# A change to a kernel

A Trainium2 kernel in Tile for eight cores. Each change is traced through the code before it is run; then its result is given, and at the end why.

## The inputs

From the reference program:

~~~python
kernel_name = 'mk_flamingo_gated_d1_seqx_r8_b5b1f0'
~~~

The reference program's inputs, by name, type and shape, before any split over the cores:

~~~text
x: bfloat16 [16, 128, 128]
ctx_1024: bfloat16 [16, 128, 128]
g_xattn: bfloat16 [1]
g_ffn: bfloat16 [1]
L0_xattn_Wq: bfloat16 [128, 128]
L0_xattn_bq: bfloat16 [128]
L0_xattn_qk_b: bfloat16 [128]
L0_xattn_Wv: bfloat16 [128, 128]
L0_xattn_bv: bfloat16 [128]
L0_ffn_Wqkv: bfloat16 [6, 128, 3072]
L0_ffn_q_scale: bfloat16 [6, 64]
L0_ffn_k_scale: bfloat16 [6, 64]
L0_ffn_Wo: bfloat16 [6, 1024, 128]
L0_ffn_ln_g: bfloat16 [6, 128]
L0_ffn_ln_b: bfloat16 [6, 128]
L0_ffn_W1: bfloat16 [6, 128, 682]
L0_ffn_b1: bfloat16 [6, 682]
L0_ffn_W2: bfloat16 [6, 341, 128]
L0_ffn_b2: bfloat16 [6, 128]
~~~

## The kernel

This version passes the check below.

~~~python
import numpy as np
import ml_dtypes
import concourse.bass as bass
from concourse import mybir
F = mybir.dt.float32
B = mybir.dt.bfloat16
AF = mybir.ActivationFunctionType
OP = mybir.AluOpType
AX = mybir.AxisListType
NL, H, T, C = 6, 16, 128, 128
INNER, DI = 1024, 341
LN2 = 0.6931471805599453
ISC = float(1.0 / np.sqrt(128 / 16))
def input_shard_spec():
    ax = ("core_a", "core_b", "hbm")
    return {"x": (ax, None, None), "ctx_1024": (ax, None, None)}
def _tables():
    f = np.arange(32, dtype=np.float64)
    inv_freq = 1.0 / 10000.0 ** (2 * f / 64)
    t = np.arange(T, dtype=np.float64)
    ang = inv_freq[:, None] * t[None, :]
    base = (2 * f + 0.4 * 64) / (1.4 * 64)
    sc = base[:, None] ** ((t[None, :] - 64) / 16.0)
    cos, sin = np.cos(ang), np.sin(ang)
    cq, sq, ck, sk = 8 * cos * sc, 8 * sin * sc, cos / sc, sin / sc
    tab = np.stack([cq, ck, sq, sk], 1)
    tab = np.tile(tab, (4, 1, 1)).astype(np.float32)
    i = np.arange(T)
    ok = (i[None, :] >= i[:, None]) & (i[None, :] <= i[:, None] + 32)
    mask = np.where(ok, 0.0, -1e30).astype(np.float32)
    ident = np.eye(128, dtype=np.float32)
    cent = (np.eye(128) - 1.0 / 128).astype(np.float32)
    ones = np.full((128, 128), 1.0 / 128, np.float32)
    sel = np.zeros((128, 4), np.float32)
    sel[np.arange(128), np.arange(128) // 32] = 1
    cb = np.concatenate([ident, cent, ones, sel, mask], 1).astype(ml_dtypes.bfloat16)
    return tab, cb, ident
HOP = {"pe": {"pe": 0.0, "dve": 0.20, "act": 0.20, "pool": 0.20}, "dve": {"pe": 0.17, "dve": 0.13, "act": 0.15, "pool": 0.155}}
HOP["act"] = {"pe": 0.18, "dve": 0.15, "act": 0.145, "pool": 0.155}
HOP["pool"] = {"pe": 0.18, "dve": 0.15, "act": 0.15, "pool": 0.13}
TBL = 1.28
def pe(cols, n=1):
    return cols / 1945.0
def vps(n):
    return 0.065 + 0.00104 * n
def vbf(n):
    return 0.065 + 0.00052 * n
def ac(n):
    return 0.06 + 0.000833 * n
def po_(n):
    return 0.115 + 0.00195 * n
TB = {"LDG": -2.01, "R": 1.57, "S": 0.95, "T": 1.06, "X": 1.69, "XA": -0.5, "XF": 2.22, "av": 0.17, "ex": 2.99, "exF": 3.55, "exa": -4.08, "exb": -0.28, "fin": -3.27, "fl": 4.66, "flag": 6.24, "flagi": -1.43, "flags": 1.89, "ge": 5.21, "h": -3.01, "hb": 0.18, "hh": -1.34, "kr": 1.72, "ln": -2.17, "lnF": 2.06, "lna": 0.01, "lnb": 0.02, "lnc": 2.6, "ltab": 1.28, "mine": -0.53, "mk": -6.31, "mx": -4.61, "o": -0.76, "oT": 2.41, "p": 3.37, "pT": 2.1, "pc": 0.44, "pf": 6.26, "pln": 5.95, "pm": 0.02, "pn": 2.64, "pox": -1.64, "pqs": -4.48, "proj": -1.28, "pt": 0.54, "ptp": -7.92, "pv": 3.17, "pvF": 1.42, "qk": -3.37, "qks": -0.08, "qr": -2.8, "qv": 7.68, "qvT": 2.91, "qvb": -4.7, "rc": 5.37, "rs": -4.77, "sq": -1.24, "sqF": 1.05, "ss": 4.76, "st": 0.19, "sx": 5.35, "t": 3.84, "tT": -3.69, "tg": 4.68, "tge": -1.66, "tr": 1.99, "v": -3.61, "va": -4.11, "wo": -0.12, "wqvT": 1.39, "wqvTc": -0.58, "x1T": 0.61, "x1b": 4.93, "xgF": 4.72, "xn": 2.77, "xnF": 0.52, "xsA": -2.29, "xsAb": -0.22, "xsAt": 0.37, "xsFb": 2.16, "xsFt": 1.6, "y": 0.97, "y2b": 1.85, "yx": -4.48}
PEN = {"XA.act": -0.29, "XA.dve": -0.56, "XF.act": 1.13, "XF.dve": -0.72, "kr.dve": 0.56, "kr.pool": 0.32, "mine.act": -0.55, "mine.dve": -0.33, "oT.act": -0.59, "oT.dve": -0.32, "p.dve": 0.38, "p.pool": 0.88, "qk.act": -0.56, "qk.dve": 0.17, "qvT.act": 0.79, "qvT.dve": -0.18, "rot.dve": 0.76, "rot.pool": -0.39, "rs.dve": -0.64, "rs.pool": -0.18, "sq.act": 0.32, "sq.dve": -0.3, "sq.pool": 1.1, "va.act": 0.66, "va.dve": 0.04, "xgF.dve": 0.14, "xgF.pool": -0.01, "xsAb.act": 0.97, "xsAb.dve": 0.36, "xsAt.act": -0.34, "xsAt.dve": 0.12, "xsFb.act": 0.13, "xsFb.dve": 1.19, "xsFt.act": -0.06, "xsFt.dve": 0.49}
class Op:
    __slots__ = ("eng", "fn", "deps", "table", "alloc", "bias", "idx", "bl", "succ", "start", "end", "on", "uses", "name", "rel", "key", "pen", "seq")
class Sched:
    def __init__(self, banks=7):
        self.ops, self.lastw, self.readers = [], {}, {}
        self.banks = banks
        self.tiles = {}
        self.avail = {}
    def op(self, name, eng, reads, writes, fn, table=None, alloc=None, bias=0.0):
        o = Op()
        o.name, o.eng, o.fn, o.table, o.alloc, o.bias = name, eng, fn, table, alloc, bias
        o.deps, o.succ, o.idx = {}, [], len(self.ops)
        o.key = name.rstrip("0123456789")
        o.bias += TB.get(o.key, 0.0)
        o.pen = {e: PEN.get(o.key + "." + e, 0.0) for e in eng}
        o.rel = max([self.avail.get(r, 0.0) for r in reads], default=0.0)
        for r in reads:
            if r in self.lastw:
                o.deps[self.lastw[r].idx] = 1
            self.readers.setdefault(r, []).append(o)
        for w in writes:
            for q in self.readers.get(w, []):
                if q is not o:
                    o.deps[q.idx] = 1
            if w in self.lastw:
                o.deps[self.lastw[w].idx] = 1
            self.lastw[w] = o
            self.readers[w] = []
        o.uses = [r for r in list(reads) + list(writes) if r in self.tiles or r == alloc]
        if alloc is not None:
            self.tiles[alloc] = [0, None]
            o.uses = list(dict.fromkeys(o.uses + [alloc]))
        o.uses = list(dict.fromkeys(o.uses))
        for t in o.uses:
            self.tiles[t][0] += 1
        o.deps = list(o.deps)
        self.ops.append(o)
        return o
    def run(self):
        ops = self.ops
        for o in ops:
            for d in o.deps:
                ops[d].succ.append(o)
        for o in reversed(ops):
            c = min(o.eng.values())
            o.bl = c + max([s.bl + 0.15 for s in o.succ], default=0.0)
        indeg = [len(o.deps) for o in ops]
        ready = [o for o in ops if not indeg[o.idx]]
        free = {"pe": 0.0, "dve": 0.0, "act": 0.0, "pool": 0.0}
        bank_free = {i: 0.0 for i in range(self.banks)}
        left = {t: v[0] for t, v in self.tiles.items()}
        where, lastuse, last = {}, {}, {}
        seen, nseq, users, bank_by = {}, {}, {}, {}
        tstate, pending = "e", 0
        order = []
        n = len(ops)
        done = 0
        self.busy = {k: 0.0 for k in free}
        while done < n:
            best = None
            cand = []
            for o in ready:
                if o.alloc is not None and not bank_free:
                    continue
                for e, c in o.eng.items():
                    if e == "act":
                        if o.table == "e" and tstate == "g":
                            continue
                        if o.table == "g" and tstate != "g":
                            continue
                    est = max(free[e], o.rel)
                    for t in o.uses:
                        u = last.get(t)
                        if u is not None and u[1] != e and u[0] + HOP[u[1]][e] > est:
                            est = u[0] + HOP[u[1]][e]
                    for d in o.deps:
                        q = ops[d]
                        t = q.end + HOP[q.on][e]
                        if t > est:
                            est = t
                    if o.alloc is not None:
                        t = min(bank_free.values())
                        if t > est:
                            est = t
                    cand.append((est, e, c, o))
            if not cand:
                raise RuntimeError("schedule stuck")
            per = {}
            for x in cand:
                k = x[3].idx
                if k not in per or x[0] + x[2] + x[3].pen[x[1]] < per[k][0] + per[k][2] + x[3].pen[per[k][1]]:
                    per[k] = x
            tmin = min(x[0] for x in per.values())
            pick = max((x for x in per.values() if x[0] <= tmin + 0.02), key=lambda x: (x[3].bl + x[3].bias, -x[3].idx))
            est, e, c, o = pick
            if o.table == "LDG":
                pending += 1
                c = TBL if tstate != "g" else 0.0
                o.uses = o.uses
                o.name = "LDG" if c else "NOP"
                tstate = "g"
            if e == "pe":
                need = {}
                for d in o.deps:
                    q = ops[d]
                    need[q.on] = max(need.get(q.on, 0), q.seq)
                if o.alloc is not None:
                    bb = min(bank_free, key=lambda i: bank_free[i])
                    for on, sq in bank_by.get(bb, ()):
                        need[on] = max(need.get(on, 0), sq)
                new = False
                for on, sq in need.items():
                    if on != "pe" and sq > seen.get(on, 0):
                        seen[on] = sq
                        new = True
                if new:
                    c += 0.1
            nseq[e] = nseq.get(e, 0) + 1
            o.seq = nseq[e]
            for t in o.uses:
                users.setdefault(t, {})[e] = o.seq
            o.start, o.end, o.on = est, est + c, e
            free[e] = o.end
            self.busy[e] += c
            if o.alloc is not None:
                b = min(bank_free, key=lambda i: bank_free[i])
                del bank_free[b]
                where[o.alloc] = b
                self.tiles[o.alloc][1] = b
                lastuse[o.alloc] = 0.0
            for t in o.uses:
                left[t] -= 1
                last[t] = (o.end, e)
                lastuse[t] = max(lastuse[t], o.end + HOP[e]["pe"])
                if left[t] == 0:
                    bank_free[where[t]] = lastuse[t]
                    bank_by[where[t]] = list(users[t].items())
            order.append(o)
            if o.table == "g":
                pending -= 1
                if pending == 0:
                    order.append("LDE")
                    free["act"] += TBL
                    self.busy["act"] += TBL
                    tstate = "e"
            ready.remove(o)
            for s in o.succ:
                indeg[s.idx] -= 1
                if not indeg[s.idx]:
                    ready.append(s)
            done += 1
        self.order = order
        return max(o.end for o in ops)
GRP = 2
MKR = "rr2"
BIAS1 = -6.44
AVAIL = {"x_tok": 2.7, "ctx": 3.0, "wqv": 3.3, "brow": 4.0, "gg": 5.0, "qsr": 7.0, "tab": 8.0, "wqkv0": 9.0, "maskt": 12, "lnr": 13, "b1r": 14, "w10": 15, "wo0": 13, "w20": 17}
for _l in range(1, NL):
    for _k, _n in enumerate(("wqkv", "wo", "w1", "w2")):
        AVAIL[f"{_n}{_l}"] = 17 + 7 * (_l - 1) + 3 + _k
def program(S, E, safe=False):
    def x_attn(b):
        n = f"{b}"
        o = S.op
        o("st6" + n, {"dve": 0.27}, ["x_tok"], ["mv" + n], lambda e: E.bn(b))
        o("lna" + n, {"act": 0.19}, ["mv" + n], ["lta" + n], lambda e: E.ln_a(b), table="e")
        o("exa" + n, {"act": 0.10}, ["lta" + n], ["rs" + n], lambda e: E.ex_a(b), table="e")
        o("xn0" + n, {"dve": 0.22}, ["rs" + n, "mv" + n, "x_tok"], ["xn0" + n], lambda e: E.xn0(b))
        p = "p_t" + n
        o("tr" + n, {"pe": pe(384, 3)}, ["xn0" + n, "x_tok", "ctx"], [p], lambda e: E.tr0(b), alloc=p)
        o("tT" + n, {"dve": 0.27}, [p], ["tT" + n], lambda e: E.tT(b))
        p2 = "p_q" + n
        o("qvb" + n, {"pe": pe(512, 4)}, ["brow", "mv" + n], [p2], lambda e: E.qvb(b), alloc=p2)
        o("qv" + n, {"pe": pe(384, 3)}, ["tT" + n, "wqvT"], [p2], lambda e: E.qv(b))
        o("qvT" + n, {"dve": 0.47, "act": 0.4}, [p2], ["qvT" + n], lambda e: E.qvT(b, e))
        p3 = "p_s" + n
        o("sx" + n, {"pe": pe(128)}, ["qvT" + n], [p3], lambda e: E.sx(b), alloc=p3)
        o("mx" + n, {"dve": 0.40}, [p3], ["nms" + n], lambda e: E.mx(b))
        o("ex" + n, {"act": 0.34}, [p3, "nms" + n], ["pe" + n], lambda e: E.exx(b), table="e")
        o("pn" + n, {"dve": 0.35}, ["pe" + n], ["pn" + n], lambda e: E.pn(b))
        p4 = "p_p" + n
        o("ptp" + n, {"pe": pe(128)}, ["pn" + n], [p4], lambda e: E.ptp(b), alloc=p4)
        o("pT" + n, {"dve": 0.13}, [p4], ["pT" + n], lambda e: E.pT(b))
        p5 = "p_o" + n
        o("pox" + n, {"pe": pe(128)}, ["pT" + n, "qvT" + n], [p5], lambda e: E.pox(b), alloc=p5)
        o("x1b" + n, {"dve": 0.26}, [p5, "tg", "tT" + n], ["x1b" + n], lambda e: E.x1b(b))
        o("x1T" + n, {"dve": 0.26}, [p5, "tg", "tT" + n], ["x1T" + n], lambda e: E.x1T(b))
        outer_norm(b)
    def front(b, l):
        n = f"{b}"
        o = S.op
        bi = BIAS1 if b else 0.0
        pu = f"_{l}_{n}"
        for g in range(4):
            G = f"{g}{n}"
            p = f"pqk{g}" + pu
            o("proj" + G, {"pe": pe(512, 16)}, ["xsAt" + n, "xsAb" + n, f"wqkv{l}"], [p], lambda e, g=g, p=p: E.proj(b, l, g, p), alloc=p, bias=bi)
            o("qk" + G, {"act": ac(512), "dve": vps(512)}, [p], ["qk" + G], lambda e, g=g, p=p: E.qk(b, g, p, e), bias=bi)
            o("sq" + G, {"dve": vbf(512), "pool": po_(512), "act": 0.53}, ["qk" + G], ["sq" + G], lambda e, g=g: E.sq(b, g, e), bias=bi)
        ng = E.grp
        for g0 in range(0, 4, ng):
            G = f"{g0}{n}"
            p2 = f"ss{g0}" + pu
            for g in range(g0, g0 + ng):
                o(f"ss{g}{n}", {"pe": 0.085}, [f"sq{g}{n}"], [p2], lambda e, g=g, p=p2: E.ss(b, g, p), alloc=p2 if g == g0 else None, bias=bi)
            o("fl" + G, {"dve": 0.08}, [p2], ["fl" + G], lambda e, g=g0, p=p2: E.fl(b, g, p), bias=bi)
            o("ln" + G, {"act": 0.11}, ["fl" + G], ["lt" + G], lambda e, g=g0: E.ln_c(b, g), table="e", bias=bi)
            o("ex" + G, {"act": 0.20}, ["lt" + G], ["rr" + G], lambda e, g=g0: E.ex_c(b, g), table="e", bias=bi)
        for hf in range(2):
            p = f"pv{hf}" + pu
            o(f"v{hf}" + n, {"pe": pe(512)}, ["xsAt" + n, "xsAb" + n, f"wqkv{l}"], [p], lambda e, h=hf, p=p: E.vproj(b, l, h, p), alloc=p, bias=bi)
            o(f"va{hf}" + n, {"act": ac(512), "dve": vps(512)}, [p], [f"va{l % 2}{hf}" + n], lambda e, h=hf, p=p: E.va(b, l, h, p, e), bias=bi)
        for g in range(4):
            G = f"{g}{n}"
            for c in range(2):
                o(f"rot{c}" + G, {"dve": vbf(512), "pool": po_(512)}, ["qk" + G, f"ltab{l}_{2 * c}", f"ltab{l}_{2 * c + 1}"], [f"rot{c}" + G], lambda e, g=g, c=c: E.rot(b, l, g, c, e), bias=bi)
            o("rs" + G, {"dve": vbf(512), "pool": po_(512)}, ["rot0" + G, "rot1" + G], ["rs" + G], lambda e, g=g: E.rsum(b, g, e), bias=bi)
        for g0 in range(0, 4, 2):
            p = f"R{g0}" + pu
            o(f"R{g0}{n}", {"pe": pe(512, 16)}, [f"rr{g0 - g0 % E.grp}{n}"], [p], lambda e, g=g0, p=p: E.R(b, g, p), alloc=p, bias=bi)
            for g in (g0, g0 + 1):
                G = f"{g}{n}"
                o("qr" + G, {"dve": vbf(512)}, [p, "rs" + G], ["qr" + G], lambda e, g=g, p=p: E.qr(b, g, p), bias=bi)
    def back(b, l):
        n = f"{b}"
        o = S.op
        bi = BIAS1 if b else 0.0
        pu = f"_{l}_{n}"
        if safe:
            for r in range(4):
                p = f"sm{r}" + pu
                o(f"sm{r}" + n, {"pe": 1.0}, [f"qr{g}{n}" for g in range(4)], [p], lambda e, r=r, p=p: E.smax(b, r, p), alloc=p)
                o(f"nm{r}" + n, {"dve": 1.0}, [p], [f"nm{r}" + n], lambda e, r=r, p=p: E.negmax(b, r, p))
        for r in range(4):
            p = f"st{r}" + pu
            o(f"mk{r}" + n, {"pe": pe(512)}, [f"{MKR}{n}", "maskt"], [p], lambda e, r=r, p=p: E.mask(p), alloc=p, bias=bi)
        sts = [f"st{r}" + pu for r in range(4)]
        for g in range(4):
            o(f"S{g}" + n, {"pe": pe(256, 8)}, [f"qr{g}{n}"], sts, lambda e, g=g: E.scores(b, g, sts, safe), bias=bi)
        if safe:
            for r in range(4):
                o(f"ms{r}" + n, {"pe": 1.0}, [f"nm{r}" + n], sts, lambda e, r=r: E.submax(b, r, sts[r]))
        for r in range(4):
            G = f"{r}{n}"
            p = f"st{r}" + pu
            o("pt" + G, {"act": ac(512)}, [p], ["pt" + G], lambda e, r=r, p=p: E.expo(b, r, p), table="e", bias=bi)
            p2 = f"po{r}" + pu
            o("av" + G, {"pe": pe(260, 4)}, ["pt" + G, f"va{l % 2}{r // 2}{n}"], [p2], lambda e, r=r, p=p2: E.av(b, l, r, p), alloc=p2, bias=bi)
            o("rc" + G, {"dve": 0.09}, [p2], ["rc" + G] + ([f"rcL{G}"] if l == NL - 1 else []), lambda e, r=r, p=p2: E.rc(b, l, r, p), bias=bi)
            o("o" + G, {"dve": vps(256)}, [p2, "rc" + G], ["o" + G], lambda e, r=r, p=p2: E.o(b, l, r, p), bias=bi)
            p3 = f"pot{r}" + pu
            o("T" + G, {"pe": pe(256, 2)}, ["o" + G], [p3], lambda e, r=r, p=p3: E.trans(b, r, p), alloc=p3, bias=bi)
            o("oT" + G, {"dve": 0.20, "act": ac(256)}, [p3], ["oT" + G], lambda e, r=r, p=p3: E.oT(b, r, p, e), bias=bi)
        py = "py" + pu
        o("yx" + n, {"pe": 0.135}, ["oT0" + n, "X" + n], [py], lambda e: E.yx(b, py), alloc=py, bias=bi)
        for r in range(4):
            o(f"wo{r}" + n, {"pe": pe(256, 2)}, [f"oT{r}" + n, f"wo{l}"], [py], lambda e, r=r: E.wo(b, l, r, py), bias=bi)
        cp = {"act": 0.17, "dve": 0.2}
        o("xsFt" + n, cp, [py], ["xsFt" + n], lambda e: E.xst(b, py, 0, e), bias=bi)
        o("xsFb" + n, cp, [py], ["xsFb" + n], lambda e: E.xsb(b, py, 0, e), bias=bi)
        o("XF" + n, cp, [py], ["X" + n], lambda e: E.xres(b, py, e), bias=bi - 3)
        pc = "pc" + pu
        o("pc" + n, {"pe": pe(128)}, ["xsFt" + n, "xsFb" + n], [pc], lambda e: E.pc(b, pc), alloc=pc, bias=bi)
        o("sqF" + n, {"act": 0.16}, [pc], ["sqF" + n], lambda e: E.sqF(b, pc), bias=bi)
        o("pvF" + n, {"pe": pe(128)}, ["sqF" + n], [pc], lambda e: E.pvF(b, pc), bias=bi)
        o("lnF" + n, {"act": 0.25}, [pc], ["ltF" + n], lambda e: E.lnF(b, pc), table="e", bias=bi)
        o("exF" + n, {"act": 0.20}, ["ltF" + n], ["rsF" + n], lambda e: E.exF(b), table="e", bias=bi)
        o("LDG", {"act": TBL}, ["rsF" + n], ["gtab" + n], None, table="LDG", bias=bi)
        o("xnF" + n, {"dve": 0.26}, [pc, "rsF" + n, "lnconst"], ["xnF" + n], lambda e: E.xnF(b, l, pc), bias=bi)
        ph = [f"ph{k}" + pu for k in range(2)]
        for k in (1, 0):
            o(f"hb{k}" + n, {"pe": pe(768, 6)}, ["b1r", "lnconst", f"w1{l}", "xsFt" + n], [ph[k]], lambda e, k=k: E.hbias(l, k, ph[k]), alloc=ph[k], bias=bi)
            o(f"h{k}" + n, {"pe": pe(384, 3)}, ["xnF" + n, f"w1{l}"], [ph[k]], lambda e, k=k: E.h(b, l, k, ph[k]), bias=bi)
        o("ge" + n, {"act": 0.37}, [ph[1], "gtab" + n], ["ge" + n], lambda e: E.ge(b, ph[1]), table="g", bias=bi + 5)
        o("hh" + n, {"dve": 0.47}, [ph[0], "ge" + n], ["hh" + n], lambda e: E.hh(b, ph[0]), bias=bi)
        p2 = "py2" + pu
        o("y2b" + n, {"pe": 0.27}, ["xnF" + n, "X" + n, "lnconst"], [p2], lambda e: E.y2b(b, l, p2), alloc=p2, bias=bi)
        o("y2" + n, {"pe": pe(384, 3)}, ["hh" + n, f"w2{l}"], [p2], lambda e: E.y2(b, l, p2), bias=bi)
        if l < NL - 1:
            o("xsAt" + n, cp, [p2], ["xsAt" + n], lambda e: E.xst(b, p2, 1, e), bias=bi)
            o("xsAb" + n, cp, [p2], ["xsAb" + n], lambda e: E.xsb(b, p2, 1, e), bias=bi)
            o("XA" + n, cp, [p2], ["X" + n], lambda e: E.xres(b, p2, e), bias=bi - 3)
        else:
            o("fin" + n, {"dve": 0.27}, [p2, "x1T" + n, "tg"], ["fin" + n], lambda e: E.fin(b, p2))
    def final(b):
        n = f"{b}"
        p = "pf" + n
        S.op("pf" + n, {"pe": pe(512)}, ["fin" + n], [p], lambda e: E.pf(b, p), alloc=p)
        S.op("mine" + n, {"act": 0.2, "dve": 0.2}, [p], ["mine" + n], lambda e: E.mine(b, p, e))
    def outer_norm(b):
        n = f"{b}"
        o = S.op
        p6 = "p_m" + n
        o("pm" + n, {"pe": pe(128)}, ["x1b" + n], [p6], lambda e: E.pm(b), alloc=p6)
        o("sq0" + n, {"act": 0.17}, [p6], ["sq0" + n], lambda e: E.sq0(b))
        o("pv0" + n, {"pe": pe(128)}, ["sq0" + n], [p6], lambda e: E.pv0(b))
        o("lnb" + n, {"act": 0.25}, [p6], ["ltb" + n], lambda e: E.ln_b(b), table="e")
        o("exb" + n, {"act": 0.20}, ["ltb" + n], ["rstd0" + n], lambda e: E.ex_b(b), table="e")
        o("xsA0" + n, {"dve": 0.40}, ["rstd0" + n, p6], ["xsAt" + n, "xsAb" + n], lambda e: E.xs0(b))
        o("X0" + n, {"dve": 0.20}, ["rstd0" + n, p6], ["X" + n], lambda e: E.X0(b))
    if safe:
        for b in range(2):
            outer_norm(b)
            for l in range(NL):
                front(b, l)
                back(b, l)
            final(b)
        return
    o = S.op
    S.avail.update(AVAIL)
    o("wqvT", {"pe": pe(256, 2)}, ["wqv"], ["p_w"], lambda e: E.pw(), alloc="p_w")
    o("wqvTc", {"dve": 0.2}, ["p_w"], ["wqvT"], lambda e: E.wqvTc())
    o("tge", {"act": 0.1}, ["gg"], ["tge"], lambda e: E.tge(), table="e")
    o("tg", {"dve": 0.4}, ["tge"], ["tg"], lambda e: E.tg())
    o("pqs", {"pe": pe(64)}, ["qsr"], ["p_qs"], lambda e: E.pqs(), alloc="p_qs")
    o("qks", {"dve": 0.1}, ["p_qs"], ["qks"], lambda e: E.qks())
    o("pln", {"pe": pe(64)}, ["lnr"], ["p_ln"], lambda e: E.pln(), alloc="p_ln")
    o("lnc", {"dve": 0.17}, ["p_ln"], ["lnconst"], lambda e: E.lnc())
    x_attn(0)
    x_attn(1)
    for l in range(NL):
        for k in range(4):
            o(f"ltab{l}", {"pool": 0.57}, ["qks", "tab"], [f"ltab{l}_{k}"], lambda e, l=l, k=k: E.ltab(l, k))
    for l in range(NL):
        for b in range(2):
            front(b, l)
        for b in range(2):
            back(b, l)
    for b in range(2):
        final(b)
    o("flag", {"dve": 0.75}, [f"rcL{r}{b}" for r in range(4) for b in range(2)], ["fok"], lambda e: E.flag(), bias=-100)
def kernel(tc, ins, outs):
    nc = tc.nc
    out = outs[0]
    tab_np, cb_np, id_np = _tables()
    tab_d = nc.inline_tensor(tab_np.reshape(128, 512), name="ropetab")
    cb_d = nc.inline_tensor(cb_np, name="constb")
    idf_d = nc.inline_tensor(id_np, name="identf")
    from contextlib import ExitStack
    es = ExitStack()
    with es:
        P = es.enter_context(tc.sbuf_pool(name="pers", bufs=1))
        PS = es.enter_context(tc.psum_pool(name="ps", bufs=1))
        dma = nc.sync.dma_start
        x_tok = P.tile([128, 2, 128], B, name="x_tok")
        ctx_tok = P.tile([128, 2, 128], B, name="ctx_tok")
        cb = P.tile([128, 388], B, name="cb")
        idf = P.tile([128, 128], F, name="idf")
        tab = P.tile([128, 2, 2, 128], F, name="tab")
        wqv = P.tile([128, 2, 128], B, name="wqv")
        gg = P.tile([128, 2], B, name="gg")
        brow = P.tile([1, 3, 128], B, name="brow")
        qsr = P.tile([12, 2, 4, 32], B, name="qsr")
        lnr = P.tile([12, 128], B, name="lnr")
        b1r = P.tile([1, NL, 2, 384], B, name="b1r")
        b2r = P.tile([1, NL, 128], B, name="b2r")
        maskt = P.tile([128, 128], B, name="maskt")
        wqkv = [P.tile([128, 3072], B, name=f"wqkv{l}") for l in range(NL)]
        wo = [P.tile([128, 8, 128], B, name=f"wo{l}") for l in range(NL)]
        w1 = [P.tile([128, 2, 384], B, name=f"w1{l}") for l in range(NL)]
        w2 = [P.tile([128, 3, 128], B, name=f"w2{l}") for l in range(NL)]
        dma(out=x_tok[:], in_=ins["x"][:, :, :].rearrange("b t c -> t b c"))
        nc.scalar.dma_start(out=cb[:], in_=cb_d[:, 0:388])
        dma(out=ctx_tok[:], in_=ins["ctx_1024"][:, :, :].rearrange("b t c -> t b c"))
        nc.scalar.dma_start(out=wqv[:, 0, :], in_=ins["L0_xattn_Wq"][:, :])
        dma(out=wqv[:, 1, :], in_=ins["L0_xattn_Wv"][:, :])
        for k, n in enumerate(["L0_xattn_bq", "L0_xattn_qk_b", "L0_xattn_bv"]):
            nc.gpsimd.dma_start(out=brow[:, k, :], in_=ins[n][:].unsqueeze(0))
        for k, n in enumerate(["g_xattn", "g_ffn"]):
            nc.gpsimd.dma_start(out=gg[:, k : k + 1], in_=ins[n][:].unsqueeze(0).broadcast_to((128, 1)))
        for k, n in enumerate(["L0_ffn_q_scale", "L0_ffn_k_scale"]):
            for r in range(4):
                (nc.scalar.dma_start if r % 2 else dma)(out=qsr[6 * k : 6 * k + 6, :, r, :], in_=ins[n][:, :].rearrange("l (s f) -> l s f", s=2))
        dma(out=tab[:].rearrange("p a b c -> p (a b c)"), in_=tab_d[:, :])
        nc.gpsimd.memset(b1r[:, :, :, DI:384], 0.0)
        for l in range(NL):
            dma(out=wqkv[l][:], in_=ins["L0_ffn_Wqkv"][l, :, :])
            if l == 0:
                dma(out=maskt[:], in_=cb_d[:, 388:516])
                dma(out=lnr[0:6, :], in_=ins["L0_ffn_ln_g"][:, :])
                dma(out=lnr[6:12, :], in_=ins["L0_ffn_ln_b"][:, :])
                for k in range(2):
                    dma(out=b1r[:, :, k, 0:DI], in_=ins["L0_ffn_b1"][:, k * DI : (k + 1) * DI].unsqueeze(0))
                dma(out=b2r[:], in_=ins["L0_ffn_b2"][:, :].unsqueeze(0))
            dma(out=wo[l][:], in_=ins["L0_ffn_Wo"][l, :, :].rearrange("(k p) c -> p k c", p=128))
            nc.gpsimd.memset(w1[l][:, :, DI:384], 0.0)
            dma(out=w1[l][:, :, 0:DI], in_=ins["L0_ffn_W1"][l, :, :].rearrange("c (k d) -> c k d", k=2))
            dma(out=w2[l][:, 0:2, :], in_=ins["L0_ffn_W2"][l, 0:256, :].rearrange("(k p) c -> p k c", p=128))
            dma(out=w2[l][0 : DI - 256, 2, :], in_=ins["L0_ffn_W2"][l, 256:DI, :])
            if l == 0:
                dma(out=idf[:], in_=idf_d[:, :])
        idb = cb[:, 0:128]
        cent = cb[:, 128:256]
        onesb = cb[:, 256:384]
        sel = cb[:, 384:388]
        maskb = maskt[:]
        onerow = P.tile([1, 128], B, name="onerow")
        nc.vector.memset(onerow[:], 1.0)
        epsc = P.tile([128, 2], F, name="epsc")
        nc.vector.memset(epsc[:, 0:1], 1e-5)
        nc.vector.memset(epsc[:, 1:2], 9 * LN2)
        tge_t = P.tile([128, 2], F, name="tge")
        tg_t = P.tile([128, 2], F, name="tg")
        wqvT_t = P.tile([128, 2, 128], B, name="wqvT")
        qks_t = P.tile([128, 2, 2, 12], B, name="qks")
        lngb = P.tile([128, 12], F, name="lngb")
        lnb = P.tile([128, 6], B, name="lnb")
        ltab_t = [P.tile([128, 2, 4, 128], B, name=f"ltab{l}") for l in range(NL)]
        def pt2(shape, dt, name):
            return [P.tile(shape, dt, name=f"{name}{b}") for b in range(2)]
        def pt24(shape, dt, name):
            return [[P.tile(shape, dt, name=f"{name}{b}{g}") for g in range(4)] for b in range(2)]
        x1T_t = pt2([128, 128], F, "x1T")
        X_t = pt2([128, 128], F, "X")
        xsA = pt2([128, 128], B, "xsA")
        xsF = pt2([128, 128], B, "xsF")
        vaug = [[P.tile([128, 16, 66], B, name=f"va{b}{i}") for i in range(2)] for b in range(2)]
        for b in range(2):
            nc.gpsimd.memset(xsA[b][:], 0.0)
            nc.gpsimd.memset(xsF[b][:], 0.0)
            for i in range(2):
                nc.gpsimd.memset(vaug[b][i][:, :, 64:65], 1.0)
        mine_t = [P.tile([128, 128 + 2 * i], B, name=f"mine{i}") for i in range(2)]
        nc.vector.memset(mine_t[1][:, 128:130], 1.0)
        mxf = P.tile([128, 2, 4], F, name="mxf")
        mxb = P.tile([128, 2, 16], B, name="mxb")
        okf = P.tile([128, 4], F, name="okf")
        okb = P.tile([128, 2], B, name="okb")
        nc.vector.memset(okb[:, 1:2], 1.0)
        flag_i = P.tile([1, 1], mybir.dt.int32, name="flag_i")
        stats = P.tile([128, NL, 2, 4, 4], F, name="stats")
        st6 = pt2([128, 6], F, "st6")
        mv = pt2([128, 2], F, "mv")
        sc1 = pt2([128, 8], F, "sc1")
        xn0_t = pt2([128, 128], B, "xn0")
        tT_t = pt2([128, 3, 128], B, "tT")
        qvT_t = pt2([128, 3, 128], B, "qvT")
        pe_t = pt2([128, 128], B, "pe")
        pn_t = pt2([128, 128], B, "pn")
        pT_t = pt2([128, 128], B, "pT")
        x1b_t = pt2([128, 128], B, "x1b")
        sqa = pt2([128, 128], B, "sqa")
        ltF_t = pt2([128, 128], F, "ltF")
        rsF_t = pt2([128, 128], F, "rsF")
        xnF_t = pt2([128, 128], B, "xnF")
        ge_t = pt2([128, 3, 128], B, "ge")
        hh_t = pt2([128, 3, 128], B, "hh")
        oTa = pt2([128, 8, 128], B, "oTa")
        qk_t = pt24([128, 2, 2, 128], B, "qk")
        sq_t = pt24([128, 2, 2, 128], B, "sq")
        fl_t = pt2([128, 4, 8], F, "fl")
        lt_t = pt2([128, 4, 8], F, "lt")
        rr_t = pt2([128, 4, 8], B, "rr")
        rs_t = pt24([128, 2, 2, 128], B, "rs")
        qr_t = pt24([128, 2, 2, 128], B, "qr")
        p12_t = pt24([128, 2, 4, 128], B, "p12")
        pts_t = pt24([128, 4, 128], B, "pts")
        o_t = pt24([128, 4, 64], B, "o")
        mm = nc.tensor.matmul
        tt = nc.vector.tensor_tensor
        act = nc.scalar.activation
        V = nc.vector
        ENG = {"dve": nc.vector, "pool": nc.gpsimd}
        def copy(e, dst, src):
            if e == "act":
                return nc.scalar.copy(dst, src)
            return ENG[e].tensor_copy(dst, src)
        live = {}
        bank_of = {}
        def al(name, shape, dt=F):
            t = PS.tile(shape, dt, name=name, tag=f"bank{bank_of[name]}")
            live[name] = t
            return t
        class E:
            pairs = False
            nb = 2
            grp = GRP
            def pw(self):
                t = al("p_w", [128, 2, 128], B)
                for k in range(2):
                    nc.tensor.transpose(t[:, k, :], wqv[:, k, :], idb)
            def wqvTc(self):
                V.tensor_copy(wqvT_t[:], live["p_w"][:])
            def tge(self):
                act(tge_t[:], gg[:], AF.Exp, scale=2.0)
            def tg(self):
                V.tensor_scalar(tge_t[:], tge_t[:], 1.0, None, OP.add)
                V.reciprocal(tge_t[:], tge_t[:])
                V.tensor_scalar(tg_t[:], tge_t[:], -2.0, 1.0, OP.mult, OP.add)
            def pqs(self):
                t = al("p_qs", [128, 2, 12])
                for s in range(2):
                    mm(t[:, s, :], qsr[:, s, :, :].rearrange("p r f -> p (r f)"), idb[0:12, 0:12], start=True, stop=True)
            def qks(self):
                V.tensor_copy(qks_t[:, 0], live["p_qs"][:])
                V.tensor_copy(qks_t[:, 1, 0], live["p_qs"][:, 0])
                V.tensor_scalar(qks_t[:, 1, 1], live["p_qs"][:, 1], -1.0, None, OP.mult)
            def pln(self):
                nc.tensor.transpose(al("p_ln", [128, 12], B)[:], lnr[:], idb[0:12, 0:12])
            def lnc(self):
                V.tensor_copy(lngb[:], live["p_ln"][:])
                V.tensor_copy(lnb[:], live["p_ln"][:, 6:12])
            def ltab(self, l, i):
                s, k = i // 2, i % 2
                nc.gpsimd.tensor_tensor(
                    ltab_t[l][:, s, 2 * k : 2 * k + 2, :],
                    tab[:, s, k, :].unsqueeze(1).broadcast_to((128, 2, 128)),
                    qks_t[:, s, :, 6 * k + l : 6 * k + l + 1].broadcast_to((128, 2, 128)),
                    OP.mult,
                )
            def bn(self, b):
                V.bn_stats(st6[b][:], x_tok[:, b, :])
                V.bn_aggr(mv[b][:], st6[b][:])
            def ln_a(self, b):
                act(sc1[b][:, 0:1], mv[b][:, 1:2], AF.Ln, bias=epsc[:, 0:1])
            def ex_a(self, b):
                act(sc1[b][:, 1:2], sc1[b][:, 0:1], AF.Exp, scale=-0.5)
            def xn0(self, b):
                V.tensor_scalar(xn0_t[b][:], x_tok[:, b, :], mv[b][:, 0:1], sc1[b][:, 1:2], OP.subtract, OP.mult)
            def tr0(self, b):
                t = al(f"p_t{b}", [128, 3, 128], B)
                nc.tensor.transpose(t[:, 1, :], ctx_tok[:, b, :], idb)
                nc.tensor.transpose(t[:, 0, :], x_tok[:, b, :], idb)
                nc.tensor.transpose(t[:, 2, :], xn0_t[b][:], idb)
            def tT(self, b):
                V.tensor_copy(tT_t[b][:], live[f"p_t{b}"][:])
            def qvb(self, b):
                t = al(f"p_q{b}", [128, 3, 128])
                mm(t[:, 0, :], brow[:, 0, :], onerow[:], start=True, stop=False)
                mm(t[:, 0, :], brow[:, 1, :], onerow[:], start=False, stop=False)
                mm(t[:, 1, :], brow[:, 2, :], onerow[:], start=False, stop=False)
                mm(t[:, 2, :], onerow[:], brow[:, 2, :], start=False, stop=False)
            def qv(self, b):
                t, tT = live[f"p_q{b}"], tT_t[b]
                mm(t[:, 0, :], wqvT_t[:, 0, :], tT[:, 2, :], start=False, stop=False)
                mm(t[:, 1, :], wqvT_t[:, 1, :], tT[:, 1, :], start=False, stop=False)
                mm(t[:, 2, :], tT[:, 1, :], wqvT_t[:, 1, :], start=False, stop=True)
            def qvT(self, b, e):
                copy(e, qvT_t[b][:], live[f"p_q{b}"][:])
            def sx(self, b):
                mm(al(f"p_s{b}", [128, 128])[:], qvT_t[b][:, 0, :], qvT_t[b][:, 1, :], start=True, stop=True)
            def mx(self, b):
                V.reduce_max(sc1[b][:, 2:3], live[f"p_s{b}"][:], axis=AX.X)
                V.tensor_scalar(sc1[b][:, 3:4], sc1[b][:, 2:3], -ISC, None, OP.mult)
            def exx(self, b):
                act(pe_t[b][:], live[f"p_s{b}"][:], AF.Exp, scale=ISC, bias=sc1[b][:, 3:4], accum_out=sc1[b][:, 4:5])
            def pn(self, b):
                V.reciprocal(sc1[b][:, 5:6], sc1[b][:, 4:5])
                V.tensor_scalar(pn_t[b][:], pe_t[b][:], sc1[b][:, 5:6], None, OP.mult)
            def ptp(self, b):
                nc.tensor.transpose(al(f"p_p{b}", [128, 128], B)[:], pn_t[b][:], idb)
            def pT(self, b):
                V.tensor_copy(pT_t[b][:], live[f"p_p{b}"][:])
            def pox(self, b):
                mm(al(f"p_o{b}", [128, 128])[:], qvT_t[b][:, 2, :], pT_t[b][:], start=True, stop=True)
            def x1b(self, b):
                V.scalar_tensor_tensor(x1b_t[b][:], live[f"p_o{b}"][:], tg_t[:, 0:1], tT_t[b][:, 0, :], OP.mult, OP.add)
            def x1T(self, b):
                V.scalar_tensor_tensor(x1T_t[b][:], live[f"p_o{b}"][:], tg_t[:, 0:1], tT_t[b][:, 0, :], OP.mult, OP.add)
            def pm(self, b):
                mm(al(f"p_m{b}", [128, 2, 128])[:, 0, :], cent, x1b_t[b][:], start=True, stop=True)
            def sq0(self, b):
                act(sqa[b][:], live[f"p_m{b}"][:, 0, :], AF.Square)
            def pv0(self, b):
                mm(live[f"p_m{b}"][:, 1, :], onesb, sqa[b][:], start=True, stop=True)
            def ln_b(self, b):
                act(ltF_t[b][:], live[f"p_m{b}"][:, 1, :], AF.Ln, bias=epsc[:, 0:1])
            def ex_b(self, b):
                act(rsF_t[b][:], ltF_t[b][:], AF.Exp, scale=-0.5)
            def xs0(self, b):
                d, r = live[f"p_m{b}"][:, 0, :], rsF_t[b]
                tt(xsA[b][0:64, :], d[0:64, :], r[0:64, :], OP.mult)
                tt(xsA[b][64:128, 1:128], d[64:128, 0:127], r[64:128, 0:127], OP.mult)
            def X0(self, b):
                tt(X_t[b][:], live[f"p_m{b}"][:, 0, :], rsF_t[b][:], OP.mult)
            def proj(self, b, l, g, p):
                t = al(p, [128, 2, 2, 128])
                for k in range(2):
                    for s in range(2):
                        for r in range(4):
                            o = 1024 * k + 64 * (4 * r + g) + 32 * s
                            mm(t[32 * r : 32 * r + 32, k, s, :], wqkv[l][:, o : o + 32], xsA[b][:], start=True, stop=True)
            def qk(self, b, g, p, e):
                copy(e, qk_t[b][g][:], live[p][:])
            def sq(self, b, g, e):
                if e == "act":
                    act(sq_t[b][g][:], qk_t[b][g][:], AF.Square)
                else:
                    ENG[e].tensor_tensor(sq_t[b][g][:], qk_t[b][g][:], qk_t[b][g][:], OP.mult)
            def ss(self, b, g, p):
                t = al(p, [128, GRP, 8]) if g % GRP == 0 else live[p]
                for k in range(2):
                    for s in range(2):
                        mm(t[:, g % GRP, 4 * k : 4 * k + 4], sq_t[b][g][:, k, s, :], sel, start=(s == 0), stop=(s == 1))
            def fl(self, b, g, p):
                V.tensor_scalar(fl_t[b][:, g : g + GRP, :], live[p][:], 1e-24, None, OP.max)
            def ln_c(self, b, g):
                act(lt_t[b][:, g : g + GRP, :], fl_t[b][:, g : g + GRP, :], AF.Ln, scale=float(2**18))
            def ex_c(self, b, g):
                act(rr_t[b][:, g : g + GRP, :], lt_t[b][:, g : g + GRP, :], AF.Exp, scale=-0.5, bias=epsc[:, 1:2])
            def vproj(self, b, l, h, p):
                t = al(p, [128, 8, 64])
                mm(t[:].rearrange("p a b -> p (a b)"), xsA[b][:], wqkv[l][:, 2048 + 512 * h : 2560 + 512 * h], start=True, stop=True)
            def va(self, b, l, h, p, e):
                copy(e, vaug[b][l % 2][:, 8 * h : 8 * h + 8, 0:64], live[p][:])
            def rot(self, b, l, g, c, e):
                ENG[e].tensor_tensor(p12_t[b][g][:, c], qk_t[b][g][:].rearrange("p k s t -> p (k s) t"), ltab_t[l][:, c], OP.mult)
            def rsum(self, b, g, e):
                p = p12_t[b][g]
                ENG[e].tensor_tensor(rs_t[b][g][:], p[:, 0].rearrange("p (k s) t -> p k s t", k=2), p[:, 1].rearrange("p (k s) t -> p k s t", k=2)[:, :, ::-1, :], OP.add)
            def R(self, b, g0, p):
                t = al(p, [128, 2, 2, 128], B)
                for g in (g0, g0 + 1):
                    for k in range(2):
                        for r in range(4):
                            nc.tensor.transpose(t[32 * r : 32 * r + 32, g - g0, k, :], rr_t[b][:, g, 4 * k + r : 4 * k + r + 1].broadcast_to((128, 32)), idb)
            def qr(self, b, g, p):
                tt(qr_t[b][g][:], rs_t[b][g][:], live[p][:, g % 2].unsqueeze(2).broadcast_to((128, 2, 2, 128)), OP.mult)
            def mask(self, p):
                t = al(p, [128, 4, 128])
                mm(t[:], idb, maskb.unsqueeze(1).broadcast_to((128, 4, 128)), start=True, stop=False)
            def smax(self, b, r, p):
                t = al(p, [128, 4, 128])
                sl = slice(32 * r, 32 * r + 32)
                mm(t[:], maskb, idb.unsqueeze(1).broadcast_to((128, 4, 128)), start=True, stop=False)
                for g in range(4):
                    for s in range(2):
                        mm(t[:, g, :], qr_t[b][g][sl, 0, s, :], qr_t[b][g][sl, 1, s, :], start=False, stop=(s == 1 and g == 3))
            def negmax(self, b, r, p):
                V.reduce_max(mxf[:, 0, :], live[p][:], axis=AX.X)
                V.tensor_scalar(mxf[:, 1, :], mxf[:, 0, :], -1.0, None, OP.mult)
                V.tensor_copy(mxb[:, 0, 4 * r : 4 * r + 4], mxf[:, 1, :])
                tt(mxb[:, 1, 4 * r : 4 * r + 4], mxf[:, 1, :], mxb[:, 0, 4 * r : 4 * r + 4], OP.subtract)
            def submax(self, b, r, p):
                for g in range(4):
                    for i in range(2):
                        mm(live[p][:, g, :], mxb[:, i, 4 * r + g : 4 * r + g + 1].broadcast_to((128, 128)), idb, start=False, stop=(g == 3 and i == 1))
            def scores(self, b, g, ps, safe=False):
                for s in range(2):
                    for r, p in enumerate(ps):
                        sl = slice(32 * r, 32 * r + 32)
                        mm(live[p][:, g, :], qr_t[b][g][sl, 1, s, :], qr_t[b][g][sl, 0, s, :], start=False, stop=(s == 1 and g == 3 and not safe))
            def expo(self, b, r, p):
                act(pts_t[b][r][:], live[p][:], AF.Exp)
            def av(self, b, l, r, p):
                t = al(p, [128, 4, 66])
                for g in range(4):
                    mm(t[:, g, 0:65], pts_t[b][r][:, g, :], vaug[b][l % 2][:, 4 * r + g, 0:65], start=True, stop=True)
            def rc(self, b, l, r, p):
                V.reciprocal(stats[:, l, b, r, :], live[p][:, :, 64])
            def o(self, b, l, r, p):
                tt(o_t[b][r][:], live[p][:, :, 0:64], stats[:, l, b, r, :].unsqueeze(2).broadcast_to((128, 4, 64)), OP.mult)
            def trans(self, b, r, p):
                t = al(p, [128, 2, 128], B)
                for c in range(2):
                    nc.tensor.transpose(t[:, c, :], o_t[b][r][:, 2 * c : 2 * c + 2, :].rearrange("p a b -> p (a b)"), idb)
            def oT(self, b, r, p, e):
                copy(e, oTa[b][:, 2 * r : 2 * r + 2, :], live[p][:])
            def yx(self, b, p):
                mm(al(p, [128, 128])[:], idf[:], X_t[b][:], start=True, stop=False)
            def wo(self, b, l, r, p):
                for c in range(2):
                    mm(live[p][:], wo[l][:, 2 * r + c, :], oTa[b][:, 2 * r + c, :], start=False, stop=(r == 3 and c == 1))
            def xst(self, b, p, w, e):
                copy(e, (xsF[b], xsA[b])[w][0:64, :], live[p][0:64, :])
            def xsb(self, b, p, w, e):
                copy(e, (xsF[b], xsA[b])[w][64:128, 1:128], live[p][64:128, 0:127])
            def xres(self, b, p, e):
                copy(e, X_t[b][:], live[p][:])
            def pc(self, b, p):
                mm(al(p, [128, 2, 128])[:, 0, :], cent, xsF[b][:], start=True, stop=True)
            def sqF(self, b, p):
                act(sqa[b][:], live[p][:, 0, :], AF.Square)
            def pvF(self, b, p):
                mm(live[p][:, 1, :], onesb, sqa[b][:], start=True, stop=True)
            def lnF(self, b, p):
                act(ltF_t[b][:], live[p][:, 1, :], AF.Ln, bias=epsc[:, 0:1])
            def exF(self, b):
                act(rsF_t[b][:], ltF_t[b][:], AF.Exp, scale=-0.5)
            def xnF(self, b, l, p):
                V.scalar_tensor_tensor(xnF_t[b][:], live[p][:, 0, :], lngb[:, l : l + 1], rsF_t[b][:], OP.mult, OP.mult)
            def hbias(self, l, k, p):
                t = al(p, [128, 3, 128])
                for c in range(3):
                    cs = slice(128 * c, 128 * c + 128)
                    mm(t[:, c, :], b1r[:, l, k, cs], onerow[:], start=(c == 0), stop=False)
                for c in range(3):
                    cs = slice(128 * c, 128 * c + 128)
                    mm(t[:, c, :], w1[l][:, k, cs], lnb[:, l : l + 1].broadcast_to((128, 128)), start=False, stop=False)
            def h(self, b, l, k, p):
                for c in range(3):
                    cs = slice(128 * c, 128 * c + 128)
                    mm(live[p][:, c, :], w1[l][:, k, cs], xnF_t[b][:], start=False, stop=(c == 2))
            def ge(self, b, p):
                act(ge_t[b][:], live[p][:], AF.Gelu)
            def hh(self, b, p):
                tt(hh_t[b][:], live[p][:], ge_t[b][:], OP.mult)
            def y2b(self, b, l, p):
                t = al(p, [128, 128])
                mm(t[:], idf[:], X_t[b][:], start=True, stop=False)
                mm(t[:], b2r[:, l, :], onerow[:], start=False, stop=False)
            def y2(self, b, l, p):
                for c in range(3):
                    kk = 128 if c < 2 else DI - 256
                    mm(live[p][:], w2[l][0:kk, c, :], hh_t[b][0:kk, c, :], start=False, stop=(c == 2))
            def flag(self):
                st = stats[:].rearrange("p l b r g -> p (l b r g)")
                V.reduce_max(okf[:, 0:1], st, axis=AX.X)
                V.tensor_reduce(okf[:, 1:2], st, axis=AX.X, op=OP.min)
                V.tensor_scalar(okf[:, 2:3], okf[:, 1:2], 1e-25, None, OP.is_ge)
                V.scalar_tensor_tensor(mine_t[1][:, 128:129], okf[:, 0:1], 1e25, okf[:, 2:3], OP.is_le, OP.mult)
            def fin(self, b, p):
                V.scalar_tensor_tensor(ltF_t[b][:], live[p][:], tg_t[:, 1:2], x1T_t[b][:], OP.mult, OP.add)
            def pf(self, b, p):
                nc.tensor.transpose(al(p, [128, 128])[:], ltF_t[b][:], idf[:])
            def mine(self, b, p, e):
                copy(e, mine_t[b][:, 0:128], live[p][:])
        em = E()
        S = Sched()
        program(S, em)
        S.run()
        for k, v in S.tiles.items():
            bank_of[k] = v[1]
        with tc.manual_schedule(engines={mybir.EngineType.PE, mybir.EngineType.Activation, mybir.EngineType.DVE, mybir.EngineType.Pool}):
            nc.scalar.preload_act_table_set("natural_log_exp_and_others")
            warm = PS.tile([128, 512], F, name="warm", tag="bank7")
            pe_t_end = 3.0
            for o in S.order:
                if o != "LDE" and o.on == "pe":
                    gap = o.start - pe_t_end
                    while gap > 0.18:
                        n = 256 if gap > 0.3 else 128
                        mm(warm[:, 0:n], idb, cb[:, 0:n], start=True, stop=True)
                        gap -= n / 1945.0 + 0.02
                    pe_t_end = o.end
                if o == "LDE":
                    nc.scalar.preload_act_table_set("natural_log_exp_and_others")
                elif o.name == "LDG":
                    nc.scalar.preload_act_table_set("gelu_and_others")
                elif o.name != "NOP":
                    o.fn(o.on)
        class Direct:
            def __init__(self):
                self.tiles, self.k = {}, 0
            def op(self, name, eng, reads, writes, fn, table=None, alloc=None, bias=0.0):
                if alloc is not None:
                    bank_of[alloc] = self.k % 7
                    self.k += 1
                if table == "LDG":
                    nc.scalar.preload_act_table_set("gelu_and_others")
                    return
                fn("act" if "act" in eng else list(eng)[0])
                if table == "g":
                    nc.scalar.preload_act_table_set("natural_log_exp_and_others")
        every = [P.tile([128, 8, 128 + 2 * i], B, name=f"every{i}") for i in range(2)]
        def gather(i):
            with tc.collective(replica_groups=[list(range(8))], shared_outs=[every[i][:]], sems=1) as cc:
                (recv,) = cc.sems
                cc.remote_dma_broadcast_einops(every[i][:], mine_t[i][:], remote_sem=recv, repeat="R p f -> S p R f")
                cc.wait_inc(recv, 16, acquire=[every[i][:]])
            nc.sync.dma_start(out=out[:, :, :].rearrange("(r b) t c -> t b r c", b=2)[:, i], in_=every[i][:, :, 0:128])
        gather(0)
        gather(1)
        V.tensor_reduce(okb[:, 0:1], every[1][:, :, 128], axis=AX.X, op=OP.min)
        bank_of["p_flag"] = 0
        mm(al("p_flag", [1, 1])[:], okb[:, 0:1], okb[:, 1:2], start=True, stop=True)
        V.tensor_scalar(flag_i[:], live["p_flag"][:], -1.0, 128.0, OP.mult, OP.add)
        bad = nc.values_load(flag_i[0:1, 0:1], min_val=0, max_val=128, skip_runtime_bounds_check_because="a count of partitions")
        with tc.If(bad > 0):
            with tc.manual_schedule(engines={mybir.EngineType.PE, mybir.EngineType.Activation, mybir.EngineType.DVE, mybir.EngineType.Pool}):
                nc.scalar.preload_act_table_set("natural_log_exp_and_others")
                program(Direct(), em, safe=True)
            gather(0)
            gather(1)
~~~

## The check

Each version is built for the chip and then run in the instruction-level simulator with its race detector on. The run must end, and the outputs must be finite and agree with the reference within bounds. A version can fail by a data race, a semaphore race, a deadlock, NaN or inf, wrong values, a read of memory that it has not written, or a refusal by the build. The simulator fills memory that was never written with NaN and refuses most reads of bytes that still belong to an earlier tile. Tile gives a tile its slot at its first write; tiles of one tag take their slots in the order in which the code first writes them, while other ready work may be reordered; a deadlock over slots is found when the kernel is built. The race detector takes semaphore waits and drains, with what follows from them, as order. Queue order serves between TensorE's matmuls and transposes, except in the row-tile case below; on another engine it does not order a compute instruction's write after an earlier compute instruction's read, whatever the distance. It also counts as data races, when nothing orders them, two engines on one PSUM bank and 32-partition quadrant, reads included; two matmuls from different row tiles of one tiling mode into one bank and quadrant; and two Pool instructions in which different Q7 cores both read or both write the same 16 partitions, the cores being counted from each operand's start partition. A wait on an engine's compute instruction covers its earlier compute instructions. Most reads of SBUF or PSUM bytes last written under another tensor's name are refused, padding included.

## Change 1, to the kernel above

~~~diff
--- before.py
+++ after.py
@@ -403,7 +403,7 @@
         wqv = P.tile([128, 2, 128], B, name="wqv")
         gg = P.tile([128, 2], B, name="gg")
         brow = P.tile([1, 3, 128], B, name="brow")
-        qsr = P.tile([12, 2, 4, 32], B, name="qsr")
+        qsr = P.tile([12, 64], B, name="qsr")
         lnr = P.tile([12, 128], B, name="lnr")
         b1r = P.tile([1, NL, 2, 384], B, name="b1r")
         b2r = P.tile([1, NL, 128], B, name="b2r")
@@ -415,15 +415,14 @@
         dma(out=x_tok[:], in_=ins["x"][:, :, :].rearrange("b t c -> t b c"))
         nc.scalar.dma_start(out=cb[:], in_=cb_d[:, 0:388])
         dma(out=ctx_tok[:], in_=ins["ctx_1024"][:, :, :].rearrange("b t c -> t b c"))
-        nc.scalar.dma_start(out=wqv[:, 0, :], in_=ins["L0_xattn_Wq"][:, :])
+        dma(out=wqv[:, 0, :], in_=ins["L0_xattn_Wq"][:, :])
         dma(out=wqv[:, 1, :], in_=ins["L0_xattn_Wv"][:, :])
         for k, n in enumerate(["L0_xattn_bq", "L0_xattn_qk_b", "L0_xattn_bv"]):
             nc.gpsimd.dma_start(out=brow[:, k, :], in_=ins[n][:].unsqueeze(0))
         for k, n in enumerate(["g_xattn", "g_ffn"]):
             nc.gpsimd.dma_start(out=gg[:, k : k + 1], in_=ins[n][:].unsqueeze(0).broadcast_to((128, 1)))
         for k, n in enumerate(["L0_ffn_q_scale", "L0_ffn_k_scale"]):
-            for r in range(4):
-                (nc.scalar.dma_start if r % 2 else dma)(out=qsr[6 * k : 6 * k + 6, :, r, :], in_=ins[n][:, :].rearrange("l (s f) -> l s f", s=2))
+            dma(out=qsr[6 * k : 6 * k + 6, :], in_=ins[n][:, :])
         dma(out=tab[:].rearrange("p a b c -> p (a b c)"), in_=tab_d[:, :])
         nc.gpsimd.memset(b1r[:, :, :, DI:384], 0.0)
         for l in range(NL):
@@ -543,7 +542,7 @@
             def pqs(self):
                 t = al("p_qs", [128, 2, 12])
                 for s in range(2):
-                    mm(t[:, s, :], qsr[:, s, :, :].rearrange("p r f -> p (r f)"), idb[0:12, 0:12], start=True, stop=True)
+                    mm(t[:, s, :], qsr[:, 32 * s : 32 * s + 32].unsqueeze(1).broadcast_to((12, 4, 32)), idb[0:12, 0:12], start=True, stop=True)
             def qks(self):
                 V.tensor_copy(qks_t[:, 0], live["p_qs"][:])
                 V.tensor_copy(qks_t[:, 1, 0], live["p_qs"][:, 0])
~~~

### Trace

1. Hunks in order.
   - `qsr` changes from `[12, 2, 4, 32]` to `[12, 64]` bf16: 512 bytes per partition become 128, same pool `P`, same name.
   - The `wqv[:, 0, :]` load moves from the scalar queue to the sync queue.
   - Eight loads of `qsr` (two names, four `r`) become two, each `[6, 64]`, on sync.
   - `pqs` takes its first matmul operand as `qsr[:, 32*s : 32*s+32].unsqueeze(1).broadcast_to((12, 4, 32))` in place of a rearranged contiguous view. PSUM tile `p_qs` and its bank are unchanged.

2. Who writes `qsr` before `pqs`? For k=0, `qsr[0:6, :]` from `L0_ffn_q_scale`; for k=1, `qsr[6:12, :]` from `L0_ffn_k_scale`. The old source was `ins[n][:, :].rearrange("l (s f) -> l s f", s=2)` with f=32, so the source is `[6, 64]`. The shapes `[6, 64]` and `[6, 64]` agree. All 12 rows and 64 columns are written, so no NaN remains. Both sides are bf16 as before: the old sync and scalar loads could not cast either, since the Trainium skill ties a casting DMA to the GpSimd queue.

3. Are the values in the same place? Old: `qsr[row, s, r, f] = scale[row, 32s+f]`, read for s as column `32r+f`. New: for s=0, columns 0..31 repeated by a step-0 dim of 4, so stationary column `32r+f` is `scale[row, f]`. For s=1, columns 32..63, giving `scale[row, 32+f]`. Column 0 is `scale[row,0]`, column 33 (r=1, f=1) is `scale[row,1]`, column 127 (r=3, f=31) is `scale[row,31]`. Old and new are equal for each s.

4. Is the shape of the new expression legal? `qsr[:, 0:32]` is `[12, 32]`; `unsqueeze(1)` gives `[12, 1, 32]`; the broadcast gives `[12, 4, 32]`. Strides are [row 64, 12], [0, 4], [1, 32]. The partition dim steps one row, as required, and the later dims stay within the row: the largest offset is 32+31=63, below 64.

5. Can a stationary operand have two free dims with a zero step? The matmul passes it as `lhsT`, K=12, M=4*32=128, output `t[:, s, :]` of `[128, 12]`. In the passing code, `submax` gives `mxb[:, i, ...].broadcast_to((128, 128))` as `lhsT`, and `R` gives a step-0 broadcast as the transpose input; these are step-0 stationary operands with a single free dim. A multi-dim moving operand with a step-0 dim is in `mask`: `maskb.unsqueeze(1).broadcast_to((128, 4, 128))`. A stationary operand of several free dims is not among the passing matmuls: old `pqs` flattened with `rearrange("p r f -> p (r f)")`, `trans` flattens `"p a b -> p (a b)"` to `[128, 128]`.

6. Does the new form then meet a rule against it? The skill's SBUF page describes an operand as a start address with step and count pairs in a 4-D layout, partitions coming from dim 0 alone; a `[0,4],[1,32]` pair fits. The fast weight load wants 128 columns and a bounded "column step", described as four chunks of 32 columns, packed or strided, whose spacing is 32 steps. With a two-dim pattern the chunk start is not one step multiple; here four chunks of 32 each are at the same address. That is a code generation matter; the simulator works from the access pattern. What remains open is a builder check on the rank of `lhsT` or on output shape: `t[:, s, :]` has 128 partitions against a free size of 128, which agrees if free size is the product. `mask` shows that matmul accepts a 3-D moving side, output `[128, 4, 128]` matching it. For the stationary side no printed line settles this, and the Trainium skill does not say otherwise than the 4-D layout. In `trans`, the rearranged view is of a contiguous slice, which shows style rather than a rule.

7. Does the PSUM flag use survive? Both matmuls use `start=True, stop=True` into columns 0..11 and 12..23 of one bank. Neither accumulates, so the second clearing the bits of the first does no damage. K=12 from partition 0, M=128, one row tile. Unchanged.

8. Is `wqv` on sync ordered with `pw`? `pw` transposes `wqv[:, k, :]`; Tile tracks both writes and waits for each load's semaphore. Writes cover disjoint columns. `AVAIL` only feeds the host-side ordering, so a later arrival costs time only. Scalar now issues just `cb`; nothing counted those loads by hand.

9. Other readers of `qsr`? Only `pqs`. SBUF shrinks by 384 bytes per partition. No name loses its writer.

10. Weighing: values, coverage and order hold. The riskiest access is the `(12, 4, 32)` stationary operand; its pattern fits the 4-D tensor layout and gives exactly the old 128 columns. A builder refusal of that rank is the only fault left possible. The forecast is a pass.

Verdict before the run: it passes the check (chance of passing: 80 in 100).

### Result

The version was refused by the build.

~~~text
AssertionError: matmul: the stationary operand (lhsT) lowers to [[64, 12], [0, 4], [1, 32]], which must be a [K, M] pattern with exactly one free dimension (got 3 dims including the partition dim); slice or rearrange lhsT so its free dims merge (the compiler back end: "RHS AP can only have one free dimension")
~~~

## Trying a fix

Steps 5, 6 and 10 left this open: the change's `pqs` stationary operand lowers to `[[64, 12], [0, 4], [1, 32]]`, two free dimensions where exactly one is allowed. Strides 0 and 1 cannot merge. A repair must place each half at four partition blocks; 32-column matmuls like `proj`'s suffice.

~~~diff
--- before.py
+++ after.py
@@ -543,5 +543,6 @@
                 t = al("p_qs", [128, 2, 12])
                 for s in range(2):
-                    mm(t[:, s, :], qsr[:, 32 * s : 32 * s + 32].unsqueeze(1).broadcast_to((12, 4, 32)), idb[0:12, 0:12], start=True, stop=True)
+                    for r in range(4):
+                        mm(t[32 * r : 32 * r + 32, s, :], qsr[:, 32 * s : 32 * s + 32], idb[0:12, 0:12], start=True, stop=True)
             def qks(self):
                 V.tensor_copy(qks_t[:, 0], live["p_qs"][:])
~~~

Each `lhsT` is now `[12, 32]` with one free dimension, and partition `32r+f` still receives `scale[row, 32s+f]`. Eight matmuls cover all 128 partitions and 24 columns. All share row tile 0, so column tiles may share the bank, and the second `start=True` per quadrant clears bits, not data. The new risk is the pairing of K=12 with output starts 32, 64 and 96, which `proj` shows only for K=128. A pass is likely. Chance of passing: 92 in 100.

The patched version passed the check.

The run confirms that eight `[12, 32]` stationary operands pass the build, and that K=12 with output starts 32, 64 and 96 passes the check; the patched version was not run on a chip. The patch cures the fault and adds no order. The two loads and the 128-byte `qsr` row stay; the price is eight matmuls in `pqs` in place of two. No other printed line needs mending.

## Why change 1 failed

The rule comes from the message: a stationary operand, outside the DoubleRow modes, must lower to exactly one free dimension. Two free dims, each with a count above 1, merge only if the outer step equals the inner step times the inner count, here 1 × 32 = 32; the repeat step is 0. In the passing kernel the four copies lay in memory, 32 elements apart, and `rearrange("p r f -> p (r f)")` merged them into one run of 128.

On a chip. The build refuses this version, so no program exists and nothing reaches a chip.

The trace in hindsight. Steps 5 and 6 reached the right place, and step 6 left a builder check on the rank of `lhsT` open; step 10 then weighed it too lightly. Step 6 says "a `[0,4],[1,32]` pair fits", and step 10 takes the general 4-D operand layout of the Trainium skill's SBUF page as support for a stationary operand. That layout describes operands in general and does not grant every operand role all its dims. Step 5 had already noted that no passing matmul has a stationary operand of several free dims.

The printed code hinted at the rule: old `pqs` and `trans` both flatten to one free dim, and the broadcasts in `submax` and `R` step by 0 in a single dim, while moving operands such as `mask`'s keep more. Step 6's "style rather than a rule" was the assumption. The stride arithmetic of step 4 was right but was not carried on to ask whether 0 and 1 merge. `proj` already showed the form that the patched version uses: 32-column stationary operands, each with its own block of 32 output partitions.

To carry over. When a change replaces stored copies by a broadcast view in a matmul's stationary operand, write out its steps and counts and check that the free dims merge into one; a step-0 repeat of a run longer than one element does not.
